# A change to a kernel

A Trainium2 kernel in raw Bass. Each change is traced through the code before it is run; then its result is given, and at the end why.

## The inputs

From the reference program:

~~~python
kernel_name = 'mk_flamingo_gated_d2_seqx_r8_715ac1'
~~~

The reference program's inputs, by name, type and shape:

~~~text
x: float32 [8, 128, 256]
ctx_2048: float32 [8, 128, 256]
g_xattn: float32 [2]
g_ffn: float32 [2]
L0_xattn_Wq: float32 [256, 256]
L0_xattn_bq: float32 [256]
L0_xattn_Wk: float32 [256, 256]
L0_xattn_bk: float32 [256]
L0_xattn_Wv: float32 [256, 256]
L0_xattn_bv: float32 [256]
L0_xattn_Wo: float32 [256, 256]
L0_xattn_bo: float32 [256]
L0_ffn_router_w: float32 [256, 8]
L0_ffn_gate_w: float32 [8, 256, 512]
L0_ffn_up_w: float32 [8, 256, 512]
L0_ffn_down_w: float32 [8, 512, 256]
L1_xattn_q_w: float32 [256, 256]
L1_xattn_q_b: float32 [256]
L1_xattn_k_w: float32 [256, 256]
L1_xattn_k_b: float32 [256]
L1_xattn_v_w: float32 [256, 256]
L1_xattn_v_b: float32 [256]
L1_xattn_k_img_w: float32 [256, 256]
L1_xattn_k_img_b: float32 [256]
L1_xattn_v_img_w: float32 [256, 256]
L1_xattn_v_img_b: float32 [256]
L1_xattn_o_w: float32 [256, 256]
L1_xattn_o_b: float32 [256]
L1_xattn_norm_q_w: float32 [256]
L1_xattn_norm_k_w: float32 [256]
L1_xattn_norm_k_img_w: float32 [256]
L1_ffn_ln1_w: float32 [256]
L1_ffn_ln2_w: float32 [256]
L1_ffn_wq: float32 [256, 2048]
L1_ffn_wk: float32 [256, 2048]
L1_ffn_wv: float32 [256, 2048]
L1_ffn_wo: float32 [2048, 256]
L1_ffn_gate_w: float32 [16, 256]
L1_ffn_eg_w: float32 [16, 176, 256]
L1_ffn_eu_w: float32 [16, 176, 256]
L1_ffn_ed_w: float32 [16, 256, 176]
L1_ffn_sg_w: float32 [352, 256]
L1_ffn_su_w: float32 [352, 256]
L1_ffn_sd_w: float32 [256, 352]
~~~

## The kernel

This version passes the check below. Parts that the changes do not touch are left out, as marked.

~~~python
from contextlib import ExitStack
import concourse.bass as bass
from concourse import mybir
F32 = mybir.dt.float32
F32R = mybir.dt.float32r
BF16 = mybir.dt.bfloat16
ALU = mybir.AluOpType
ACT = mybir.ActivationFunctionType
AX = mybir.AxisListType
B, S, D = 8, 128, 256
P = 128
T = B * S
C = D // P
XH, XD = 16, 16
AH, AD = 16, 128
E0, I0 = 8, 512
E1, I1, SI = 16, 176, 352
TOPK = 6
HALF = T // 2
# ... lines 20 to 22 left out
CTX = 4
SLOTS = T // P + E0 - 1
EW = 2 * C * I0 + I0 // P * D
SJ = -(-SI // P)
J1 = SJ + E1 * I1 // P
KEYS = [*range(B - CTX, B), *range(B - CTX)]
VEC = ["bv0", "bo0", "bk1", "bv1", "bo1", "nk1"]
COL = ["bk0", "bq0", "bq1", "nq1", "ln1", "ln2"]
class Chain:
    def __init__(self, eng, sem):
        self.eng, self.sem, self.base, self.n = eng, sem, 0, 0
    def link(self, ins):
        self.n += 1
        ins.then_inc(self.sem, 1)
        self.eng.wait_ge(self.sem, self.base + self.n)
# ... lines 38 to 40 left out
def after(eng, sem, n):
    if isinstance(n, int) and n <= 0:
        return
    eng.wait_ge(sem, n)
def build(nc, ctx_d, x_d, wx_d, vec_d, col_d, gate_d, rw0_d, rw1_d, moe0_d, moe1_d, attn_d, attnv_d, out_d):
    stack = ExitStack()
    with stack:
        def sb(name, shape, dt=F32, where=None):
            return (where or stack).enter_context(nc.sbuf_tensor(name, shape, dt))
        def sem(name):
            return stack.enter_context(nc.semaphore(name))
        PS = stack.enter_context(nc.psum_tensor("PS", [P, 8, 512], F32))
# ... lines 53 to 61 left out
        rank8 = sb("rank8", [P, E0])
        rw = sb("rw", [P, C, E0 + E1])
        tile_starts = sb("tile_starts", [P, B])
        upto = sb("upto", [P, E0, E0])
# ... lines 66 to 86 left out
        WE = sb("WE", [P, E0, EW], where=w0)
        FX = sb("FX", [P, B, D], where=w0)
        rT = sb("rT", [P, C, T], where=w0)
        class Xb:
            def __init__(m, n, where):
# ... lines 92 to 97 left out
                m.prob = [buf(f"prob{i}", XH, S) for i in range(2)]
                m.probT = buf("probT", XH, S)
                m.oT = buf("oT", 4, S)
                m.mx, m.rden, m.cx = buf("mx", XH), buf("rden", XH), buf("cx", XH, XD)
                if n == 0:
                    m.cT = [buf(f"cT{i}", C, S) for i in range(CTX)]
                    m.v17 = buf("v17", 3, XH, XD + 1)
                else:
                    m.sq = buf("sq", C, S)
        a = ExitStack()
# ... lines 108 to 121 stand in the diff
        route = sb("route", [P, B, E0], where=e)
        rexp = sb("rexp", [P, B, E0], where=e)
        hot = sb("hot", [P, B + 2, E0], where=e)
        sums_to = [sb(f"sums_to{n}", [P, 4 + B, E0], where=e) for n in (2, 4, 8)]
        rmax = sb("rmax", [P, B], where=e)
        rfirst = sb("rfirst", [P, B], where=e)
        place = sb("place", [P, B + 1, E0], where=e)
        more_than = sb("more_than", [P, E0, E0], where=e)
        tiles_of = sb("tiles_of", [P, E0], where=e)
        ends = sb("ends", [P, E0], where=e)
        starts = sb("starts", [P, E0], where=e)
        below = sb("below", [P, SLOTS, E0], where=e)
        posf = sb("posf", [P, B], where=e)
        pos = sb("pos", [P, B], mybir.dt.uint32, e)
        exf = sb("exf", [P, SLOTS], where=e)
# ... lines 137 to 142 stand in the diff
        tT = sb("tT", [P, C, T], where=l1)
        tTh = sb("tTh", [P, C, T], F32R, l1)
        tTl = sb("tTl", [P, C, T], F32R, l1)
        Z = sb("Z", [P, B, D], where=l1)
        araw = [sb(f"araw{i}", [P, 3 * D], where=l1) for i in range(2)]
        ah = [sb(f"ah{i}", [P, 3 * D], F32R, l1) for i in range(2)]
        al = [sb(f"al{i}", [P, 3 * D], F32R, l1) for i in range(2)]
        avraw = sb("avraw", [P, C, 2 * AD], where=l1)
        avh = sb("avh", [P, C, 2 * AD], F32R, l1)
        avl = sb("avl", [P, C, 2 * AD], F32R, l1)
# ... lines 153 to 201 left out
        class Xs:
            def __init__(s, n):
# ... lines 204 to 214 left out
                s.ctx_in = [sem(f"x{n}_ctx_in{i}") for i in range(CTX)]
        class f1:
# ... lines 217 to 233 left out
            w_in = [sem(f"f1_w_in{i}") for i in range(2)]
# ... lines 235 to 237 left out
            g_done = sem("f1_g_done")
            u_done = sem("f1_u_done")
# ... lines 240 to 247 left out
            tile_out = sem("f1_tile_out")
        xs = [Xs(0), Xs(1)]
        class Es:
            n_done, n_last, lg_done, ex_done, hot_done, place_done, pos_done = (
                sem("e_" + k) for k in ("n_done", "n_last", "lg_done", "ex_done", "hot_done", "place_done", "pos_done"))
            w_in, zero_in, scattered, ctx_in = (sem("e_" + k) for k in ("w_in", "zero_in", "scattered", "ctx_in"))
            gathered = [sem(f"e_gathered{b}") for b in range(B)]
            kv_done, kv_free, kms_done, krs_done = (sem("e_" + k) for k in ("kv_done", "kv_free", "kms_done", "krs_done"))
            k1_ready, kt_done, kt_free = (sem("e_" + k) for k in ("k1_ready", "kt_done", "kt_free"))
            xs_in = [sem("e_xs_in0"), sem("e_xs_in1")]
# ... lines 258 to 263 stand in the diff
        n_done, n_last, thi_done = (sem("n_" + k) for k in ("n_done", "n_last", "thi_done"))
        aw_in = [sem("aw_in0"), sem("aw_in1")]
        av_in, av_split = sem("av_in"), sem("av_split")
        aw_split, ring_done, ring_act, ring_dve, ahi_done = (
            sem(k) for k in ("aw_split", "ring_done", "ring_act", "ring_dve", "ahi_done"))
        masked, aexp_done, norm_done, wo_done = (sem(k) for k in ("masked", "aexp_done", "norm_done", "wo_done"))
        block = stack.enter_context(nc.Block())
        def pool_wait(pool, sm_, n):
            after(pool, sm_, n)
            if not isinstance(n, int):
                pool.sem_inc(pool_turns, 1)
        def barrier(eng, k):
            eng.drain().then_inc(phase_end, 1)
            eng.wait_ge(phase_end, 5 * k)
# ... lines 278 to 311 left out
        def head_product(pe, h, par, which, half, si, cs=range(C)):
# ... lines 313 to 326 left out
        def router_product(b):
            for c in range(C):
                m = nc.tensor.matmul(PS[:, 2, b * E0:(b + 1) * E0], rT[:, c, b * S:(b + 1) * S], rw[:, c, 0:E0], start=(c == 0), stop=(c == C - 1))
            return m
        def xattn_pe(pe, L):
            s, m_ = xs[L], xbs[L]
            half_of = {"K": (0, 0), "VQ"[1 - L]: (0, D), "VQ"[L]: (1, 0), "O": (1, D)}
            def weights(name, c, a0, a1):
                half, w0 = half_of[name]
                return WX[L][:, half, c, w0 + a0:w0 + a1]
# ... lines 337 to 352 left out
            def columns(name, b, src):
                out = bank(name, b)
                for o in range(C):
                    for c in range(C):
                        m = nc.tensor.matmul(out[:, o * P:(o + 1) * P], weights(name, c, o * P, (o + 1) * P), src[:, c, :], start=(c == 0), stop=(c == C - 1))
                m.then_inc(s.turn_done, 1)
            def rows(name, b, src):
                out = bank(name, b)
                for c in range(C):
                    m = nc.tensor.matmul(out[:, 0:D], src[:, c, :], weights(name, c, 0, D), start=(c == 0), stop=(c == C - 1))
                m.then_inc(s.turn_done, 1)
            def keys(b):
                pe.wait_ge(s.ctx_in[b % CTX], 16 * (b // CTX + 1))
                if b == 0:
                    pe.wait_ge(wx_in[0][0], 16)
                columns("K", b, m_.cT[b % CTX])
            def queries(b):
                read("xT", b)
                columns("Q", b, m_.xT)
# ... lines 372 to 421 left out
            def routed_turn(b):
                if b < MOST:
                    pe.wait_ge(Es.n_done, b + 1)
                else:
                    pe.wait_ge(Es.n_last, b - MOST + 1)
                rows_to_columns("F", b, FX[:, b, :])
            def input_turn(b):
                if b < MOST:
                    pe.wait_ge(n_done, b + 1)
                else:
                    pe.wait_ge(n_last, b - MOST + 1)
                rows_to_columns("F", b, FX[:, b, :])
            if L == 0:
# ... lines 435 to 437 left out
                for n in steps():
# ... lines 439 to 463 left out
                    if has(n + 2) and n not in (-2, 0):
                        rows("V", n + 2, m_.cT[(n + 2) % CTX])
# ... lines 466 to 532 left out
        def split_lo(lo, src, hi):
            return nc.vector.tensor_tensor(lo, src, hi.bitcast(F32), ALU.subtract)
        def xattn_act(act, L):
# ... lines 536 to 539 left out
            def copy(name, b, dst, n):
                nc.scalar.activation(dst, turn(name, b)[:, 0:n], ACT.Copy).then_inc(s.act_free, 1)
            def columns(name, b, dst):
                copy(name, b, dst[:, :, :].rearrange("p c s -> p (c s)"), D)
# ... lines 544 to 569 left out
            if L:
                for b in range(2):
                    act.wait_ge(Es.kt_free, KEYS.index(b) + 1)
                    for odd in range(2):
                        m = nc.scalar.activation(m_.k2T[b][:, :, odd, :], K1[:, b, :].rearrange("p (c s) -> p c s", c=C), ACT.Copy, scale=pair_rows[:, odd:odd + 1])
                    m.then_inc(s.keys_done, 1)
                key_columns(act, MOST, B)
# ... lines 577 to 579 left out
            def routed(b):
                nc.scalar.activation(rT[:, :, b * S:(b + 1) * S], turn("F", b)[:, 0:D].rearrange("p (c s) -> p c s", c=C), ACT.Copy).then_inc(s.act_free, 1)
            if L == 0:
                for n in steps():
# ... lines 584 to 587 left out
                    if has(n - 1):
                        columns("cxT", n - 1, m_.cxT)
# ... lines 590 to 609 left out
                    if n == -1:
                        columns("xT", 2, m_.xT)
# ... lines 612 to 614 left out
                    if has(n + 3) and n != -1:
                        columns("xT", n + 3, m_.xT)
                return
            for n in steps():
                if has(n + 2):
                    queries(n + 2)
                if has(n - 1):
                    columns("cxT", n - 1, m_.cxT)
# ... lines 623 to 625 left out
                if has(n + 3):
                    columns("xT", n + 3, m_.xT)
# ... lines 628 to 641 left out
        EARLY, MOST, FIRST = B // 2, B - 2, 2
        X_PARTS = [(0, FIRST), (FIRST, EARLY), (EARLY, B)]
        POWERS = [("ln1", 0, FIRST), ("ln1", FIRST, EARLY), *(("ln1", b, b + 1) for b in range(EARLY, B)), ("ln2", 0, EARLY), ("ln2", EARLY, MOST), ("ln2", MOST, MOST + 1), ("ln2", MOST + 1, B), ("ln3", 0, FIRST), ("ln3", FIRST, EARLY), ("ln3", EARLY, B),
                  ("ln4", 0, B)]
        INPUTS = [(0, 2), (2, 4), (4, MOST), (MOST, MOST + 1), (MOST + 1, B)]
# ... lines 647 to 665 left out
        def input_rows(eng, b):
            eng.wait_ge(in_power_done, 1 + [b0 <= b < b1 for b0, b1 in INPUTS].index(True))
            eng_ = nc.gpsimd if b < MOST else nc.vector
            eng_.tensor_scalar(FX[:, b, :], X[:, b, :], mv[:, b, 0:1], in_rstd[:, b:b + 1], ALU.subtract, ALU.mult).then_inc(n_done if b < MOST else n_last, 1)
        def input_high(act, b):
            act.wait_ge(xs[1].turn_done, turn_no[1]["F", b] + 1)
            for c in range(C):
                m = nc.scalar.activation(tTh[:, c, b * S:(b + 1) * S], turn_bank(1, "F", b)[:, c * P:(c + 1) * P], ACT.Copy, scale=col("ln1", c))
            m.then_inc(thi_done, 1)
        def input_low(dve, b):
            dve.wait_ge(thi_done, b + 1)
            for c in range(C):
                m = nc.vector.scalar_tensor_tensor(out=tTl[:, c, b * S:(b + 1) * S], in0=turn_bank(1, "F", b)[:, c * P:(c + 1) * P], scalar=col("ln1", c),
                                                   in1=tTh[:, c, b * S:(b + 1) * S].bitcast(F32), op0=ALU.mult, op1=ALU.subtract)
# ... lines 680 to 685 left out
        def ln_scale(out, src, b, eng=None):
            return (eng or nc.vector).tensor_scalar(out, src, mv[:, b, 0:1], rstd[:, b:b + 1], ALU.subtract, ALU.mult)
        def xattn_dve(dve, L, ch, rest_of_rows=None):
# ... lines 689 to 695 left out
            def softmax(b, g):
# ... lines 697 to 700 left out
                nc.vector.tensor_tensor(m_.prob[b % 2][:, 8 * g:8 * g + 8, :], sc, m8.unsqueeze(2).broadcast_to([P, 8, S]), ALU.subtract).then_inc(s.sub_done, 1)
# ... lines 702 to 707 left out
            def output(b):
# ... lines 709 to 716 left out
                elif L == 0 and b in (EARLY - 1, MOST - 1, MOST, B - 1):
# ... lines 718 to 721 left out
            if L == 0:
                for n in steps():
# ... lines 724 to 737 left out
                    if n == B - 1:
                        moments(ch, MOST, MOST + 1)
# ... lines 740 to 743 left out
                    if n == MOST - 1:
                        moments(ch, 0, EARLY)
                    if n == MOST:
                        moments(ch, EARLY, MOST)
                    if n == B - 1:
                        routed_row(MOST)
                moments(ch, MOST + 1, B)
                routed_row(B - 1)
                return
            for n in steps():
# ... lines 754 to 765 left out
                if n == B - 1:
                    input_rows(dve, MOST)
# ... lines 768 to 779 left out
        def routing_constants():
            for e in range(E0):
# ... lines 782 to 787 left out
            for e in range(E0):
                nc.gpsimd.memset(rank8[:, e:e + 1], float(E0 - e))
        def xattn_pool(pool, L):
# ... lines 791 to 822 left out
            for n in range(B):
# ... lines 824 to 836 left out
                if not L and n in (EARLY, MOST):
                    b0 = n // MOST * EARLY
# ... lines 839 to 849 left out
        def xattn_sp(sp):
            s = xs[0]
            def load(b):
                if b >= CTX:
                    sp.wait_ge(s.turn_done, turn_no[0]["V", b - CTX] + 1)
                sp.dma_start(xb0.cT[b % CTX][:, :, :], ctx_d[b]).then_inc(s.ctx_in[b % CTX], 16)
            def expert_weights(e):
                sp.dma_start(WE[:, e, :], moe0_d[e]).then_inc(Es.w_in, 16)
            def weights(i, half):
                sp.dma_start(WX[i][:, half, :, :], wx_d[i, half]).then_inc(wx_in[i][half], 16)
# ... lines 860 to 865 left out
            weights(0, 0)
            sp.dma_start(gates[:, :], gate_d.partition_broadcast(P)).then_inc(gate_in, 16)
            rows(1)
            weights(0, 1)
# ... lines 870 to 874 left out
            sp.dma_start(rw[:, :, 0:E0], rw0_d).then_inc(late_in, 16)
            sp.dma_start(rw[:, :, E0:E0 + E1], rw1_d).then_inc(late_in, 16)
            sp.dma_start(vecs[:, 2:, :].rearrange("p a d -> p (a d)"), vec_d[2 * D:].partition_broadcast(P)).then_inc(late_in, 16)
            for half in range(2):
                weights(1, half)
            for b in range(CTX, B):
                expert_weights(2 * (b - CTX))
                load(b)
                expert_weights(2 * (b - CTX) + 1)
# ... lines 884 to 887 left out
        def loop_tiles(eng, body, j0=0, last=0):
# ... lines 889 to 891 left out
            with eng.Fori(0, n - last) as i:
# ... lines 893 to 908 left out
        def moe_pe(pe):
            s = f1
            pe.wait_ge(late_in, 48)
            def logits():
                pe.wait_ge(s.t_done, 2 * C)
                for c in range(C):
                    for g in range(4):
                        m = nc.tensor.matmul(PS[32 * g:32 * g + E1, 3, 0:2 * S], rw[:, c, E0:], tT[:, c, 2 * S * g:2 * S * (g + 1)], start=(c == 0), stop=(c == C - 1))
# ... lines 917 to 935 left out
            def product(u, half, par, mat, opening=False):
                after(pe, (s.silu_done, s.a_done)[mat], u)
                t0 = half * HALF
                for c in range(C):
                    if opening:
                        pe.wait_ge(s.tlo, c + 1)
                    w0 = mat * D + c * P
                    m = three(pe, PS[:, mat, :], wh[par][:, w0:w0 + P], wl[par][:, w0:w0 + P],
                              tTh[:, c, t0:t0 + HALF], tTl[:, c, t0:t0 + HALF], c == 0, c == C - 1)
                m.then_inc((s.g_done, s.u_done)[mat], 1)
# ... lines 946 to 975 left out
            def tile(j, par, cnt):
                pe.wait_ge(s.w_split, 4 * j + 2)
                for half in range(2):
                    u = 2 * j + half
                    for mat in range(2):
                        if not (is_first(j) and half == 0):
                            product(u, half, par, mat)
                        if is_first(j) and half and mat == 0:
                            logits_back()
                    if half and is_last_tile(j):
                        sums_in_rows(0)
                        down_in_rows(u - 1, 0, par, 4 * j + 4)
                    elif half:
                        down(u - 1, 0, par, 4 * j + 4)
                    elif not is_first(j):
                        down(u - 1, 1, 1 - par, 4 * j)
                if isinstance(j, int) and j == SJ - 2:
                    pe.wait_ge(s.cw_done, 1)
                    for b in range(B):
                        m = nc.tensor.transpose(PS[0:E1, 2 + b // 4, b % 4 * S:(b % 4 + 1) * S], cw[:, b, :], ident[:, :])
                    m.then_inc(s.ct_done, 1)
# ... lines 997 to 999 left out
        def moe_act(act):
# ... lines 1001 to 1007 left out
            for half in range(2):
                for c in range(C):
                    act.wait_ge(s.t_done, C * half + c + 1)
                    nc.scalar.activation(tTh[:, c, half * HALF:(half + 1) * HALF], tT[:, c, half * HALF:(half + 1) * HALF], ACT.Copy).then_inc(s.thi, 1)
            def tile(j, par, cnt):
                for half in range(2):
                    if is_first(j) and half:
                        act.wait_ge(s.lg_out, 1)
                        nc.scalar.activation(pr[:, :, :], lg[:, :, :], ACT.Exp).then_inc(s.ex_done, 1)
                    u = 2 * j + half
                    act.wait_ge(s.g_done, u + 1)
                    after(act, s.a_done, u - 1)
                    nc.scalar.activation(act_s[half][:, :], PS[:, 0, :], ACT.Silu).then_inc(s.silu_done, 1)
                    if is_first(j) and half == 0:
                        act.wait_ge(s.lgt_done, 1)
                        nc.scalar.activation(lgT[:, :], PS[:, 3, 0:2 * S], ACT.Copy).then_inc(s.lgt_ready, 1)
                    if is_last_tile(j):
                        act.wait_ge(s.d_done, u - 1)
                        for c in range(C):
                            nc.scalar.activation(yT[:, c, half * HALF:(half + 1) * HALF], acc(half, c), ACT.Copy).then_inc(s.y_out, 1)
                    act.wait_ge(s.h_done, u + 1)
                    after(act, s.d_done, u - 1)
                    nc.scalar.activation(hhh[half][:, :], hh[half][:, :], ACT.Copy).then_inc(s.hi_done, 1)
                if isinstance(j, int) and j == SJ - 2:
                    act.wait_ge(s.ct_done, 1)
                    for half in range(2):
                        nc.scalar.activation(cwT[:, half * HALF:(half + 1) * HALF], PS[0:E1, 2 + half, :], ACT.Copy).then_inc(s.cwt_ready, 1)
            loop_tiles(act, tile, 0, 1)
        def moe_dve(dve, ch):
# ... lines 1037 to 1039 left out
            def unit(u, half, shared, loads=None):
                dve.wait_ge(s.u_done, u + 1)
# ... lines 1042 to 1053 left out
                split_lo(hhl[half][:, :], hh[half][:, :], hhh[half][:, :]).then_inc(s.lo_done, 1)
            def logits():
# ... lines 1056 to 1059 left out
                v.tensor_tensor(lg[:, :, :].rearrange("p (g k) e -> p g k e", k=2), scores, most.unsqueeze(3).broadcast_to([P, 4, 2, E1]), ALU.subtract).then_inc(s.lg_out, 1)
# ... lines 1061 to 1076 left out
            def weights():
                ch.link(v.tensor_reduce(red[:, :], wk[:, :, :], AX.X, ALU.add))
                ch.link(v.reciprocal(red[:, :], red[:, :]))
                v.tensor_tensor(cw[:, :, :], wk[:, :, :], wide(red[:, :]), ALU.mult).then_inc(s.cw_done, 1)
# ... lines 1081 to 1089 left out
            for half in range(2):
# ... lines 1091 to 1094 left out
                for c in range(C):
                    dve.wait_ge(s.thi, C * half + c + 1)
                    split_lo(tTl[:, c, cols_], tT[:, c, cols_], tTh[:, c, cols_]).then_inc(s.tlo, 1)
            for u, steps_ in enumerate(((logits,), (probabilities, largest), (chosen, weights), (), (), ())):
# ... lines 1099 to 1104 left out
        def moe_pool(pool):
            s = f1
            def split(j, par, a0, a1, k):
                nc.gpsimd.tensor_copy(wh[par][:, a0:a1], wraw[par][:, a0:a1]).then_inc(s.w_split, 1)
                pool_wait(pool, s.w_split, 4 * j + k + 1)
                nc.gpsimd.tensor_tensor(wl[par][:, a0:a1], wraw[par][:, a0:a1], wh[par][:, a0:a1].bitcast(F32), ALU.subtract).then_inc(s.w_split, 1)
            def tile(j, par, cnt):
                pool_wait(pool, s.w_in[par], 16 * cnt + 16)
                early = isinstance(j, int) and j < 2
                if not early:
                    pool_wait(pool, s.u_done, 2 * j - 2)
                split(j, par, 0, 2 * D, 0)
                if not early:
                    pool_wait(pool, s.d_done, 2 * j - 2)
                split(j, par, 2 * D, 3 * D, 2)
# ... lines 1120 to 1125 left out
        def moe_sp(sp):
            s = f1
            def weights(j):
                after(sp, s.w_split, 4 * j - 4)
                sp.dma_start(wraw[j % 2][:, :], moe1_d[j]).then_inc(s.w_in[j % 2], 16)
# ... lines 1131 to 1139 left out
            for j in range(SJ + 2):
                weights(j)
# ... lines 1142 to 1144 left out
            for r in range(J1 - SJ):
                token_weights(r)
                if r + SJ + 2 < J1:
                    weights(r + SJ + 2)
        def slots(eng, body):
            for j in range(3):
                body(j, j % 2, (j - 3) // 2 if j % 2 else (j - 4) // 2)
            pairs = (SLOTS - 5) // 2
            with eng.Fori(0, pairs) as i:
                body(2 * i + 3, 1, i)
                body(2 * i + 4, 0, i)
            for j in (SLOTS - 2, SLOTS - 1):
                body(j, j % 2, pairs)
        def is_last(j):
            return isinstance(j, int) and j == SLOTS - 1
        def is_first(j):
            return isinstance(j, int) and j == 0
        def is_second(j):
            return isinstance(j, int) and j == 1
        def tile_rows(d, j):
            return d.rearrange("(j p) n -> j p n", p=P)[bass.ds(j, 1), :, :].rearrange("a p n -> (a p) n")
        def ffn_pe(pe):
# ... lines 1167 to 1169 left out
            def keys_values(i):
                b = KEYS[i]
                after(pe, s.kv_free, 2 * i - 4 if i < MOST else 0)
                for c in range(C):
                    src = xb0.cT[b % CTX][:, c, :] if i < CTX else rT[:, c, b * S:(b + 1) * S]
                    m = nc.tensor.matmul(kv_bank(i), src, WX[1][:, 0, c, :], start=(c == 0), stop=(c == C - 1))
                m.then_inc(s.kv_done, 1)
# ... lines 1177 to 1179 left out
            keys_values(0)
            fill(2, 0)
            pe.wait_ge(s.hot_done, 1)
            pl = PS[:, 3, 0:(B + 1) * E0].rearrange("p (b e) -> p b e", e=E0)
# ... lines 1184 to 1186 left out
            keys_values(1)
            pe.wait_ge(s.place_read, 1)
            keys_values(2)
            pe.wait_ge(s.perm_done, 1)
            for c in range(C):
                for b in range(B):
                    m = nc.tensor.matmul(PS[:, 5, c * P:(c + 1) * P], FX[:, b, c * P:(c + 1) * P], perm[:, b, :], start=(b == 0), stop=(b == B - 1))
            m.then_inc(s.xt_done, 1)
            keys_values(3)
            def columns(par, loads):
                pe.wait_ge(s.xs_in[par], 16 * loads)
# ... lines 1198 to 1207 stand in the diff
                for k in range(I0 // P):
                    m = nc.tensor.transpose(PS[:, 4, k * P:(k + 1) * P], hs[:, k * P:(k + 1) * P], ident[:, :])
                m.then_inc(s.ht_done, 1)
            def down(j, par):
                e = pe.value_load(ex[0:1, bass.ds(j, 1)], min_val=0, max_val=E0 - 1)
                pe.wait_ge(s.ht_ready, j + 1)
                w = WE[:, bass.ds(e, 1), 2 * C * I0:EW].rearrange("p a (k n) -> p (a k) n", n=D)
                for k in range(I0 // P):
# ... lines 1216 to 1226 stand in the diff
                    keys_values(5)
                    down(0, 0)
                    pe.wait_ge(s.kv_free, 2 * MOST)
                    columns(1, 1)
                    return
                if not is_second(j):
# ... lines 1233 to 1239 stand in the diff
            pe.wait_ge(s.w_in, 16 * E0)
            slots(pe, tile)
            turn_hidden(SLOTS - 1)
            down(SLOTS - 1, (SLOTS - 1) % 2)
            for i in range(MOST, B):
                keys_values(i)
            for i in range(B):
                if i == MOST:
                    pe.wait_ge(s.kt_free, 3)
                    fill(15, 2)
                pe.wait_ge(s.k1_ready, 1 if i < MOST else 2)
                after(pe, s.kt_free, i - 3)
# ... lines 1252 to 1257 stand in the diff
                nc.scalar.activation(K1[:, KEYS[i], :], PS[:, i % 4, 0:D], ACT.Copy).then_inc(Es.kt_free, 1)
        def ffn_act(act):
            s = Es
            act.wait_ge(s.lg_done, 1)
            nc.scalar.activation(rexp[:, :, :].rearrange("p b e -> p (b e)"), PS[:, 2, 0:B * E0], ACT.Exp, scale=-1.0).then_inc(s.ex_done, 1)
            def columns(j, par):
                act.wait_ge(s.xt_done, j + 1)
                nc.scalar.activation(xsT[par][:, :, :].rearrange("p c s -> p (c s)"), PS[:, 5, 0:D], ACT.Copy).then_inc(s.xt_ready, 1)
            def hidden_columns(j):
# ... lines 1267 to 1280 stand in the diff
            key_columns(act, 0, MOST)
        def kv_bank(i):
            return PS[:, (1, 7, 3)[i % 3] if i < MOST else 4 + i - MOST, :]
        def normalise_keys(dve, i0, i1, group):
            dve.wait_ge(Es.krs_done, group)
            for i in range(i0, i1):
                b = KEYS[i]
                m = nc.vector.scalar_tensor_tensor(out=K1[:, b, :], in0=K1[:, b, :], scalar=krs8[:, i:i + 1], in1=vec("nk1"), op0=ALU.mult, op1=ALU.mult)
            m.then_inc(Es.k1_ready, 1)
# ... lines 1290 to 1295 left out
        def ffn_dve(dve, ch):
# ... lines 1297 to 1310 left out
            ch.link(v.tensor_tensor(rexp[:, :, :], route[:, :, :], rmax[:, :].unsqueeze(2).broadcast_to([P, B, E0]), ALU.is_equal))
            ch.link(v.tensor_tensor(rexp[:, :, :], rexp[:, :, :], rank8[:, :].unsqueeze(1).broadcast_to([P, B, E0]), ALU.mult))
            ch.link(v.tensor_reduce(rfirst[:, :], rexp[:, :, :], AX.X, ALU.max))
            tokens_hot = hot[:, 1:B + 1, :]
            v.tensor_tensor(tokens_hot, rexp[:, :, :], rfirst[:, :].unsqueeze(2).broadcast_to([P, B, E0]), ALU.is_equal).then_inc(s.hot_done, 1)
# ... lines 1316 to 1321 left out
            v.tensor_copy(place[:, :, :].rearrange("p b e -> p (b e)"), PS[:, 3, 0:(B + 1) * E0]).then_inc(s.place_read, 1)
            dve.wait_ge(s.place_read, 1)
            ch.link(v.tensor_tensor(more_than[:, :, :], place[:, B, :].unsqueeze(2).broadcast_to([P, E0, B]),
                                    tile_starts[:, :].unsqueeze(1).broadcast_to([P, E0, B]), ALU.is_gt))
            ch.link(v.tensor_reduce(tiles_of[:, :], more_than[:, :, :], AX.X, ALU.add))
            ch.link(v.tensor_tensor(more_than[:, :, :], upto[:, :, :], tiles_of[:, :].unsqueeze(1).broadcast_to([P, E0, E0]), ALU.mult))
            ch.link(v.tensor_reduce(starts[:, :], more_than[:, :, :], AX.X, ALU.add))
            ch.link(v.tensor_tensor(place[:, 0:B, :], place[:, 0:B, :], starts[:, :].unsqueeze(1).broadcast_to([P, B, E0]), ALU.add))
# ... lines 1330 to 1335 left out
            ch.link(v.tensor_tensor(below[:, :, :], ends[:, :].unsqueeze(1).broadcast_to([P, SLOTS, E0]),
                                    tile_ids[:, :].unsqueeze(2).broadcast_to([P, SLOTS, E0]), ALU.is_le))
            ch.link(v.tensor_reduce(exf[:, :], below[:, :, :], AX.X, ALU.add))
            ch.link(v.tensor_scalar(exf[:, :], exf[:, :], float(E0 - 1), None, ALU.min))
            v.tensor_copy(ex[:, :], exf[:, :]).then_inc(s.experts_done, 1)
            def keys_values(i0, i1, done=True):
                for i in range(i0, i1):
                    b = KEYS[i]
                    dve.wait_ge(s.kv_done, i + 1)
                    v.tensor_tensor(K1[:, b, :], kv_bank(i)[:, 0:D], vec("bk1"), ALU.add).then_inc(s.kv_free, 1)
                    v.tensor_tensor(V1[:, b, :, 0:XD], kv_bank(i)[:, D:2 * D].rearrange("p (h d) -> p h d", d=XD),
                                    vec("bv1").rearrange("p (h d) -> p h d", d=XD), ALU.add).then_inc(s.kv_free, 1)
                    dve.wait_ge(s.kv_free, 2 * i + 1)
                    m = mean_square(K1[:, b, :], kjunk[:, :], kms8[:, i:i + 1])
                    if i < i1 - 1 or not done:
                        ch.link(m)
                if done:
                    m.then_inc(s.kms_done, 1)
            def output_rows(j, par, stores):
# ... lines 1355 to 1371 stand in the diff
            keys_values(MOST, B)
        def ffn_pool(pool):
            s = Es
            pool.wait_ge(s.n_done, MOST)
            pool.wait_ge(s.n_last, B - MOST)
            pool.wait_ge(s.zero_in, 16)
# ... lines 1378 to 1387 stand in the diff
                nc.gpsimd.indirect_dma_start(FX[:, b, :], None, ys_d, bass.IndirectOffsetOnAxis(pos[:, b:b + 1], 0)).then_inc(s.gathered[b], 16)
                if b == FIRST:
                    keys_power(MOST, B, 2)
                if b == FIRST + 1:
                    power(pool, "ln3")
                if b == FIRST + 3:
                    power(pool, "ln3", FIRST)
        def ffn_sp(sp):
            s = Es
            def load(j, par):
                sp.dma_start(xs_s[par][:, :], tile_rows(xs_d, j)).then_inc(s.xs_in[par], 16)
            def store(j, par):
                sp.wait_ge(s.y_ready, j + 1)
                sp.dma_start(tile_rows(ys_d, j), y_s[par][:, :]).then_inc(s.y_out[par], 16)
            def tile(j, par, i):
                if not is_first(j) and not (isinstance(j, int) and j + 2 >= SLOTS):
                    sp.wait_ge(s.xt_done, j + 1)
                    load(j + 2, par)
                if not is_first(j):
                    store(j - 1, 1 - par)
            sp.wait_ge(s.lg_done, 1)
            rest = B - CTX
# ... lines 1410 to 1415 stand in the diff
            store(SLOTS - 1, (SLOTS - 1) % 2)
        PRE_RING, PER_RING, PRE_RA, PRE_RD, PER_R = 8, 12, 6, 2, 6
        LOOPS = (AH - 4) // 4
        def attn_pe(pe):
            def proj(h, par, which, half, si):
                head_product(pe, h, par, which, half, si)
            def values(k, si):
                value_product(pe, k, si)
            def pairs(lhs, rhs, half, si):
                for t in range(4):
                    a0 = half * HALF + t * S
                    m = nc.tensor.matmul(PS[:, si % 4, t * S:(t + 1) * S], lhs[:, a0:a0 + S], rhs[:, a0:a0 + S], start=True, stop=True)
# ... lines 1428 to 1517 left out
        def attn_act(act):
            def copy(dst, half, r, si, done):
                act.wait_ge(ring_done, r + 1)
                nc.scalar.activation(dst[:, half * HALF:(half + 1) * HALF], PS[:, si % 4, :], ACT.Copy).then_inc(done, 1)
# ... lines 1522 to 1527 left out
            def values(k, place, r, si):
                act.wait_ge(ring_done, r + 1)
                nc.scalar.activation(v4[:, place:place + 2, 2 * k * S:(2 * k + 2) * S].rearrange("p s (t d) -> p s t d", d=AD),
                                     PS[:, si % 4, :].rearrange("p (t s d) -> p s t d", s=2, d=AD), ACT.Copy).then_inc(ring_act, 1)
# ... lines 1532 to 1548 left out
            input_high(act, MOST)
# ... lines 1550 to 1562 left out
        def attn_dve(dve, ch):
# ... lines 1564 to 1567 left out
            def low_part(h, half, si):
                dve.wait_ge(ahi_done, 2 * h + half + 1)
                cols = slice(half * HALF, (half + 1) * HALF)
                split_lo(oTl[:, cols], PS[:, si % 4, :], oTh[:, cols]).then_inc(ring_dve, 1)
# ... lines 1572 to 1612 left out
        def attn_pool(pool):
            def split(h, par, dst, src, n, k):
                nc.gpsimd.tensor_copy(ah[par][:, dst:dst + n], araw[par][:, src:src + n]).then_inc(aw_split, 1)
                pool_wait(pool, aw_split, 4 * h + k + 1)
                nc.gpsimd.tensor_tensor(al[par][:, dst:dst + n], araw[par][:, src:src + n], ah[par][:, dst:dst + n].bitcast(F32), ALU.subtract).then_inc(aw_split, 1)
            def value_weights(m):
                pool_wait(pool, av_in, 16 * m + 16)
                if isinstance(m, int) and m == 1:
                    pool_wait(pool, ring_done, PRE_RING)
                elif not (isinstance(m, int) and m == 0):
                    pool_wait(pool, ring_done, PRE_RING + (2 * m - 3) * PER_RING + 10)
                nc.gpsimd.tensor_copy(avh[:, :, :], avraw[:, :, :]).then_inc(av_split, 1)
                pool_wait(pool, av_split, 2 * m + 1)
                nc.gpsimd.tensor_tensor(avl[:, :, :], avraw[:, :, :], avh[:, :, :].bitcast(F32), ALU.subtract).then_inc(av_split, 1)
            def head(h, par, cnt, first=False, pair=None):
                pool_wait(pool, aw_in[par], 16 * cnt + 16)
                if not first:
                    pool_wait(pool, ring_done, PRE_RING + (h - 2) * PER_RING - 4)
# ... lines 1631 to 1633 left out
                if not first:
                    pool_wait(pool, wo_done, h - 1)
# ... lines 1636 to 1657 left out
        def attn_sp(sp):
            def load(par, src):
                sp.dma_start(araw[par][:, :], src).then_inc(aw_in[par], 16)
            def load_values(m):
                after(sp, av_split, 2 * m)
                sp.dma_start(avraw[:, :, :].rearrange("p c n -> p (c n)"), attnv_d[bass.ds(m, 1), :, :].rearrange("a p n -> (a p) n")).then_inc(av_in, 16)
            def load_heads(i):
                for par in range(2):
                    sp.wait_ge(aw_split, 4 * (2 * i + par) - 4)
                    load(par, attn_d[bass.ds(2 * i + par, 1), :, :].rearrange("a p n -> (a p) n"))
# ... lines 1668 to 1688 left out
        def _(pool):
# ... lines 1690 to 1704 left out
            power(pool, "ln2", MOST)
            power(pool, "ln2", MOST + 1)
# ... lines 1707 to 1732 left out
        def _(dve):
# ... lines 1734 to 1767 left out
            for b in range(B - 1):
                add_experts(dve, ch, b)
                if b == FIRST - 1:
                    moments(ch, 0, FIRST)
                    normalise_keys(dve, MOST, B, 2)
# ... lines 1773 to 1787 left out
def kernel(**inputs):
# ... lines 1789 to 1792 left out
    def columns(m):
        return m.reshape(C, P, -1).transpose(1, 0, 2)
    def cross(k, v, q, o):
        return np.stack([columns(np.concatenate([m.T for m in two], axis=1)) for two in ((k, v), (q, o))])
    def expert_tiles(gate, up, down, J):
        pad = ((0, J * P - gate.shape[0]), (0, 0))
        g, u, d = (np.pad(m, pad) for m in (gate, up, down))
        cols = [m.reshape(J, P, C, P).transpose(0, 3, 2, 1).reshape(J, P, D) for m in (g, u)]
        return np.concatenate(cols + [d.reshape(J, P, D)], axis=2)
    def by_partition(w):
        return w.reshape(E0, -1, P, w.shape[2]).transpose(0, 2, 1, 3).reshape(E0, P, -1)
    heads = [a["L1_ffn_" + k].reshape(C, P, AH, AD).transpose(2, 1, 0, 3).reshape(AH, P, D) for k in ("wq", "wk")]
    arrays = {
# ... lines 1806 to 1814 left out
        "rw0": columns(a["L0_ffn_router_w"]),
        "rw1": columns(a["L1_ffn_gate_w"].T),
# ... lines 1817 to 1830 left out
~~~

## The check

Each version is built for the chip and then run in the instruction-level simulator with its race detector on. The run must end, and the outputs must be finite and agree with the reference within bounds. A version can fail by a data race, a semaphore race, a deadlock, NaN or inf, wrong values, a read of memory that it has not written, or a refusal by the build. The simulator fills memory that was never written with NaN and refuses most reads of bytes that still belong to an earlier tile.

## Change 1, to the kernel above

~~~diff
--- before.py
+++ after.py
@@ -108,14 +108,10 @@
         xb0 = Xb(0, a)
         a.close()
         e = ExitStack()
-        xs_s = [sb(f"xs_s{i}", [P, D], where=e) for i in range(2)]
-        xsT = [sb(f"xsT{i}", [P, C, P], where=e) for i in range(2)]
+        xsT = [sb(f"xsT{i}", [P, C, P], F32R, e) for i in range(2)]
         gs2 = sb("gs", [P, 2, I0], where=e)
         gs = [gs2[:, i, :] for i in range(2)]
         perm = gs2[:, :, :].rearrange("p a n -> p (a n)").rearrange("p (b s) -> p b s", b=B)
-        hs = sb("hs", [P, I0], where=e)
-        hT = sb("hT", [P, I0 // P, P], where=e)
-        y_s = [sb(f"y_s{i}", [P, D], where=e) for i in range(2)]
         kms8 = sb("kms8", [P, B], where=e)
         krs8 = sb("krs8", [P, B], where=e)
         kjunk = sb("kjunk", [P, D], where=e)
@@ -137,6 +133,13 @@
         ex = sb("ex", [P, SLOTS], mybir.dt.int32, e)
         K1 = sb("K1", [P, B, D], where=e)
         V1 = sb("V1", [P, B, XH, XD + 1], where=e)
+        xsTl = [sb(f"xsTl{i}", [P, C, P], F32R, e) for i in range(2)]
+        wgh = [sb(f"wgh{i}", [P, C, I0], F32R, e) for i in range(2)]
+        xs_s = [sb(f"xs_s{i}", [P, D], where=e) for i in range(2)]
+        hs = sb("hs", [P, I0], where=e)
+        hT = sb("hT", [P, I0 // P, P], where=e)
+        y_s = [sb(f"y_s{i}", [P, D], where=e) for i in range(2)]
+        wgl = [sb(f"wgl{i}", [P, C, I0], F32R, e) for i in range(2)]
         e.close()
         w0.close()
         l1 = ExitStack()
@@ -258,6 +261,8 @@
             y_out = [sem("e_y_out0"), sem("e_y_out1")]
             xt_done, xt_ready, g_done, u_done, silu_done = (sem("e_" + k) for k in ("xt_done", "xt_ready", "g_done", "u_done", "silu_done"))
             place_read, ids_done, perm_done, h_ready, ht_done, ht_ready, d_done, y_ready = (sem("e_" + k) for k in ("place_read", "ids_done", "perm_done", "h_ready", "ht_done", "ht_ready", "d_done", "y_ready"))
+            xt_low, w_high = sem("e_xt_low"), sem("e_w_high")
+            w_low = [sem(f"e_w_low{i}") for i in range(2)]
             sums_done, experts_done, zeroed = sem("e_sums_done"), sem("e_experts_done"), sem("e_zeroed")
         z_done = sem("z_done")
         in_stats, in_power_done = sem("in_stats"), sem("in_power_done")
@@ -1198,10 +1203,17 @@
                 for c in range(C):
                     m = nc.tensor.transpose(PS[:, 5, c * P:(c + 1) * P], xs_s[par][:, c * P:(c + 1) * P], ident[:, :])
                 m.then_inc(s.xt_done, 1)
-            def up(e, par, mat, done):
-                w = WE[:, bass.ds(e, 1), mat * C * I0:(mat + 1) * C * I0].rearrange("p a (c n) -> p (a c) n", c=C)
+            def up(j, par, mat, done):
+                out = PS[:, 2 * mat + par, :]
                 for c in range(C):
-                    m = nc.tensor.matmul(PS[:, 2 * mat + par, :], xsT[par][:, c, :], w[:, c, :], start=(c == 0), stop=(c == C - 1))
+                    pe.wait_ge(s.w_high, 4 * j + 2 * mat + c + 1)
+                    nc.tensor.matmul(out, xsT[par][:, c, :], wgh[mat][:, c, :], start=(c == 0), stop=False)
+                    if mat == 0 and c == 0:
+                        pe.wait_ge(s.xt_low, j + 1)
+                    nc.tensor.matmul(out, xsTl[par][:, c, :], wgh[mat][:, c, :], start=False, stop=False)
+                for c in range(C):
+                    pe.wait_ge(s.w_low[(mat + c) % 2], 2 * j + mat + 1)
+                    m = nc.tensor.matmul(out, xsT[par][:, c, :], wgl[mat][:, c, :], start=False, stop=(c == C - 1))
                 m.then_inc(done, 1)
             def turn_hidden(j):
                 pe.wait_ge(s.h_ready, j + 1)
@@ -1216,11 +1228,10 @@
                     m = nc.tensor.matmul(PS[:, 6 + par, 0:D], hT[:, k, :], w[:, k, :], start=(k == 0), stop=(k == I0 // P - 1))
                 m.then_inc(s.d_done, 1)
             def tile(j, par, i):
-                e = pe.value_load(ex[0:1, bass.ds(j, 1)], min_val=0, max_val=E0 - 1)
                 pe.wait_ge(s.xt_ready, j + 1)
-                up(e, par, 0, s.g_done)
+                up(j, par, 0, s.g_done)
                 if is_first(j):
-                    up(e, par, 1, s.u_done)
+                    up(j, par, 1, s.u_done)
                     pe.wait_ge(s.ctx_in, 16 * C)
                     keys_values(4)
                     turn_hidden(0)
@@ -1233,7 +1244,7 @@
                     turn_hidden(j - 1)
                 if not is_last(j):
                     columns(1 - par, i + 3 - par)
-                up(e, par, 1, s.u_done)
+                up(j, par, 1, s.u_done)
                 if not is_second(j):
                     down(j - 1, 1 - par)
             pe.wait_ge(s.experts_done, 1)
@@ -1252,6 +1263,11 @@
                 for c in range(C):
                     m = nc.tensor.transpose(PS[:, i % 4, c * P:(c + 1) * P], K1[:, KEYS[i], c * P:(c + 1) * P], ident[:, :])
                 m.then_inc(s.kt_done, 1)
+        def expert_columns(e, mat, c):
+            a0 = (mat * C + c) * I0
+            return WE[:, bass.ds(e, 1), a0:a0 + I0].rearrange("p a n -> p (a n)")
+        def low_weights(eng, e, mat, c, done):
+            eng.tensor_tensor(wgl[mat][:, c, :], expert_columns(e, mat, c), wgh[mat][:, c, :].bitcast(F32), ALU.subtract).then_inc(done, 1)
         def key_columns(act, i0, i1):
             for i in range(i0, i1):
                 act.wait_ge(Es.kt_done, i + 1)
@@ -1267,14 +1283,33 @@
                 act.wait_ge(s.ht_done, j + 1)
                 nc.scalar.activation(hT[:, :, :].rearrange("p k s -> p (k s)"), PS[:, 4, :], ACT.Copy).then_inc(s.ht_ready, 1)
             def tile(j, par, i):
+                e = None if is_last(j) else expert(j + 1)
                 act.wait_ge(s.g_done, j + 1)
                 nc.scalar.activation(gs[par][:, :], PS[:, par, :], ACT.Silu).then_inc(s.silu_done, 1)
                 if is_first(j):
+                    weights(e, 0)
+                    act.wait_ge(s.u_done, 1)
+                    weights(e, 1)
                     hidden_columns(0)
-                elif not is_second(j):
+                    columns(1, 1)
+                    return
+                if not is_second(j):
                     hidden_columns(j - 1)
                 if not is_last(j):
                     columns(j + 1, 1 - par)
+                    weights(e, 0)
+                    act.wait_ge(s.u_done, j + 1)
+                    weights(e, 1)
+            def expert(j):
+                return act.value_load(ex[0:1, bass.ds(j, 1)], min_val=0, max_val=E0 - 1)
+            def weights(e, mat):
+                for c in range(C):
+                    nc.scalar.activation(wgh[mat][:, c, :], expert_columns(e, mat, c), ACT.Copy).then_inc(s.w_high, 1)
+            act.wait_ge(s.experts_done, 1)
+            act.wait_ge(s.w_in, 16 * E0)
+            e = expert(0)
+            weights(e, 0)
+            weights(e, 1)
             columns(0, 0)
             slots(act, tile)
             hidden_columns(SLOTS - 1)
@@ -1355,17 +1390,46 @@
                 dve.wait_ge(s.d_done, j + 1)
                 after(dve, s.y_out[par], 16 * stores)
                 v.tensor_copy(y_s[par][:, :], PS[:, 6 + par, 0:D]).then_inc(s.y_ready, 1)
+            def low_columns(j, par):
+                dve.wait_ge(s.xt_ready, j + 1)
+                split_lo(xsTl[par][:, :, :].rearrange("p c s -> p (c s)"), PS[:, 5, 0:D], xsT[par][:, :, :].rearrange("p c s -> p (c s)")).then_inc(s.xt_low, 1)
+            def expert(j):
+                return dve.value_load(ex[0:1, bass.ds(j, 1)], min_val=0, max_val=E0 - 1)
+            def low_gates(j, e):
+                for c in range(C if is_first(j) else 1):
+                    dve.wait_ge(s.w_high, 4 * j + c + 1)
+                    low_weights(v, e, 0, c, s.w_low[c])
+            def low_ups(j, e):
+                for c in range(0 if is_first(j) else 1, C):
+                    dve.wait_ge(s.w_high, 4 * j + c + 3)
+                    low_weights(v, e, 1, c, s.w_low[1 - c])
             def tile(j, par, i):
+                e = None if is_last(j) else expert(j + 1)
+                if not is_first(j) and not is_last(j):
+                    low_columns(j + 1, 1 - par)
                 dve.wait_ge(s.u_done, j + 1)
                 dve.wait_ge(s.silu_done, j + 1)
                 v.tensor_tensor(hs[:, :], gs[par][:, :], PS[:, 2 + par, :], ALU.mult).then_inc(s.h_ready, 1)
+                if not is_last(j):
+                    low_gates(j + 1, e)
                 if is_first(j):
                     keys_values(4, MOST)
                     output_rows(0, 0, 0)
+                    low_columns(1, 1)
+                    low_ups(1, e)
                     normalise_keys(dve, 0, MOST, 1)
-                elif not is_second(j):
+                    return
+                if not is_second(j):
                     output_rows(j - 1, 1 - par, i + 1)
-            keys_values(0, 4, False)
+                if not is_last(j):
+                    low_ups(j + 1, e)
+            dve.wait_ge(s.experts_done, 1)
+            e = expert(0)
+            low_gates(0, e)
+            keys_values(0, 1, False)
+            low_columns(0, 0)
+            low_ups(0, e)
+            keys_values(1, 4, False)
             slots(dve, tile)
             output_rows(SLOTS - 1, (SLOTS - 1) % 2, (SLOTS - 1) // 2)
             dve.wait_ge(s.kms_done, 1)
@@ -1378,10 +1442,23 @@
             pool.wait_ge(s.pos_done, 1)
             for b in range(B):
                 nc.gpsimd.indirect_dma_start(xs_d, bass.IndirectOffsetOnAxis(pos[:, b:b + 1], 0), FX[:, b, :], None).then_inc(s.scattered, 16)
+            def low_parts(j):
+                e = pool.value_load(ex[0:1, bass.ds(j, 1)], min_val=0, max_val=E0 - 1)
+                pool_wait(pool, s.w_high, 4 * j + 2)
+                low_weights(nc.gpsimd, e, 0, 1, s.w_low[1])
+                pool_wait(pool, s.w_high, 4 * j + 3)
+                low_weights(nc.gpsimd, e, 1, 0, s.w_low[1])
+            def tile(j, par, i):
+                if not is_last(j):
+                    low_parts(j + 1)
+                if is_first(j):
+                    keys_power(0, MOST, 1)
             def keys_power(b0, b1, group):
                 pool.wait_ge(s.kms_done, group)
                 nc.gpsimd.tensor_tensor(krs8[:, b0:b1], kms8[:, b0:b1], mhalf[:, b0:b1], ALU.pow).then_inc(s.krs_done, 1)
-            keys_power(0, MOST, 1)
+            pool.wait_ge(s.experts_done, 1)
+            pool.wait_ge(s.u_done, 1)
+            slots(pool, tile)
             for par in range(2):
                 pool.wait_ge(s.y_out[par], 16 * ((SLOTS + 1 - par) // 2))
             for b in range(B):
@@ -1410,6 +1487,7 @@
             for c in range(C):
                 sp.dma_start(rT[:, c, 0:rest * S].rearrange("p (b s) -> p b s", b=rest), ctx_d[0:rest, :, c, :].rearrange("b p s -> p b s")).then_inc(s.ctx_in, 16)
             sp.wait_ge(s.scattered, 16 * B)
+            sp.wait_ge(s.kv_done, CTX)
             load(1, 1)
             load(2, 0)
             slots(sp, tile)
~~~

### Trace

1. The hunks, in order.
 - Scope `e`: `xs_s`, `hs`, `hT`, `y_s` leave the front, and `xsT` becomes F32R. After `V1` come `xsTl`, `wgh`, `xs_s`, `hs`, `hT`, `y_s`, `wgl`.
 - Semaphores `xt_low`, `w_high`, `w_low[0..1]` are added.
 - PE `up` takes `j` and multiplies high and low F32R parts into bank `2*mat+par`. The PE's `value_load` in `tile` goes.
 - `expert_columns` and `low_weights` are added.
 - ACT copies weights to `wgh` and counts `w_high`.
 - DVE forms `xsTl` from bank 5 and parts of `wgl`.
 - Pool forms the rest of `wgl`, and `keys_power(0, MOST, 1)` moves into its tile 0.
 - SP waits for `kv_done` 4 before it loads `xs_s`.

2. Layout in bytes per partition, from the start of `e`. `xsT` 2048, `gs2` 4096, `kms8`/`krs8` 64 and `kjunk` 1024 give 7232. The routing buffers through `ex` add 3352, giving about 10584. `K1` ends at about 18776, `V1` at 27480, `xsTl` at 29528, `wgh` at 37720, `xs_s` at 39768, `hs` at 41816, `hT` at 43864, `y_s` at 45912 and `wgl` at about 54104, to within a few bytes. In the old layout `V1` ended at about 35672.

3. Does a new buffer land on live `cT`? `xb0` is in the closed scope `a`, yet `keys_values(0..3)` still reads `xb0.cT`. The printed buffers before it take 16384+8192+2048+64+64+1024 = 27776, plus those in left-out lines 92 to 97. Those hold at least `xT`, `cxT` and `k2T`, but their total is not printed. If it is about 10 KB, `cT` covers about 4 KB from roughly 37.7 KB, under `xs_s` and `hs`. The added `sp.wait_ge(s.kv_done, CTX)` protects exactly `xs_s`. `hs`, `hT` and `y_s` are written after `u_done` 1 or later, behind all four products on the PE. `wgh` and `wgl` are written earlier and rely on lying on either side. The deciding lines are left out, so this stays a risk and not a finding.

4. Space. `WE` 98304, `FX` 8192, `rT` 8192 and `e` about 54104 make about 168792. Known permanent buffers (two `WX` of 8192, `X` 8192, `vecs` 6144) bring about 199.5 KB in decimal, against about 212,800 bytes. Most of the remaining permanent buffers are not printed, so no total can be formed.

5. `w_high` counts. ACT alone increments it: 1 to 4 for tile 0, then 4(j+1)+1..2 after `g_done` j+1 and +3..4 after `u_done` j+1. PE waits for `4 * j + 2 * mat + c + 1`: 1,2,3,4 for tile 0, 5..8 for tile 1, 29..32 for tile 7, 57..60 for tile 14. All are reached, since `weights` is skipped only at j=14.

6. `w_low` counts. In tile 0 DVE does all four: gate c0 on [0], gate c1 on [1], up c0 on [1], up c1 on [0]. Both reach 2. From tile 1 on, DVE keeps gate c0 and up c1 on [0], and Pool does gate c1 and up c0 on [1]. PE waits for 2j+1 and then 2j+2 on each. Could DVE's and Pool's increments of [1] mix? Pool first passes `pool.wait_ge(s.u_done, 1)`, and `u_done` 1 follows PE's wait for `w_low[1]` at 2. The change of owner is ordered.

7. Overwrites of `wgh`. `wgh[0]` is rewritten after `g_done` j+1. The product that gives it waited on both low parts, so the DVE and Pool reads of `wgh[0]` are also over. `wgh[1]` follows `u_done` j+1 in the same way. `wgl[0]` c1 on Pool waits for `w_high` 4(j+1)+2, behind ACT's wait on `g_done`. Its `wgl[1]` c0 waits for 4(j+1)+3, behind `u_done`. DVE passes `u_done` itself. No reader remains.

8. Bank 5 and `xsTl`. ACT copies bank 5, then DVE reads it after `xt_ready`, so the two reads do not coincide. PE next writes bank 5 in `columns` inside tile j, after `pe.wait_ge(s.xt_low, j + 1)`. DVE writes `xsTl[1-par]` for j+1 in tile j. Its last reader was tile j-1's up product, and DVE waited for that `u_done` one tile earlier. At the end, `kv_bank(7)` is bank 5, used after tile 14's reads.

9. Start-up deadlock? ACT waits for `experts_done` and `w_in` 128, copies the weights, then runs `columns(0, 0)`. DVE runs `low_gates(0)`, `keys_values(0, 1)`, then waits for `xt_ready` 1. PE gives `xt_done` 1 before `keys_values(3)`, whose wait is `kv_free` 2, met by that one key. PE then reaches tile 0; DVE gives `xt_low` 1 and the up parts, then keys 1 to 3. `keys_values(4)` needs `kv_free` 4 and `keys_values(5)` needs 6; both come from keys 1 and 2.

10. Tile 0 further. DVE gives `h_ready` 1, then waits for `w_high` 5, which ACT gives without needing DVE. Keys 4 and 5 bring `kv_free` to 12, PE runs `columns(1, 1)`, ACT gives `xt_ready` 2, and DVE gives `xt_low` 2. Pool passes `w_high` 6 and 7, then `kms_done` 1, and gives `krs_done` 1 for `normalise_keys`. The circle is open.

11. Middle tile 7. PE: gate, turn 6, columns 8, up, down 6. DVE waits for `xt_ready` 9, which needs ACT after `g_done` 8 and `ht_done` 7; `h_ready` 7 came in DVE's tile 6. `low_ups(8)` waits for `w_high` 36, given after `u_done` 8. Tile 14 has no next load, and `expert(14)` in tile 13 stays inside the 15 slots.

12. Do unsynchronised reads appear? `ex` is read on ACT, DVE and Pool, each after `experts_done`. DVE and Pool never wait for `w_in`, but each waits for `w_high`, which ACT gives after `act.wait_ge(s.w_in, 16 * E0)`. SBUF data is on both inputs of the subtraction and starts at partition 0, so the quadrant rule in the Trainium skill's VectorE page is not touched.

13. Operands. Every `up` product now has F32R on both sides, written by ACT, DVE or Pool, as `tTh`, `tTl` and `wl` are. Pool touches no PSUM here. The bank has one `start=True` at c=0 and `stop` on the last, with 512 fp32 columns. `p (a n)` merges a dimension of size 1, like the `p (a k) n` view in `down`. The values are hi·hi + lo·hi + hi·lo, so only lo·lo is dropped.

14. `K1` and `V1` move 8192 bytes lower. They stay live into layer 1, where `l1` buffers reuse addresses. Which early writes reach that range is in left-out lines, so this also stays open.

15. Weighing. Every count, reuse and start-up chain in print closes. The riskiest access is ACT's early write of `wgh` and DVE's of `wgl` beside live `cT`. The SP line closes only `xs_s`, though the order of the new buffers fits a layout chosen around `cT`. The forecast is a pass; a data race from an overlay comes next.

Verdict before the run: it passes the check (chance of passing: 77 in 100).

### Result

The version passed the check. It also gave the right result on a Trainium2 chip.

## Why change 1 passed

A near version failed with a semaphore race:

~~~text
SemaphoreRace: Pool (I-504) increments semaphore 233:e_w_low1 from 2 to 3 and is not ordered after PE (I-3149)'s wait for it >= 2, which can be met by DVE (I-6181) (incremented it to 2) and also by this update: on hardware the wait may pass after either.
~~~

From that version to this one:

~~~diff
--- before.py
+++ after.py
@@ -1458,4 +1458,5 @@
                 nc.gpsimd.tensor_tensor(krs8[:, b0:b1], kms8[:, b0:b1], mhalf[:, b0:b1], ALU.pow).then_inc(s.krs_done, 1)
             pool.wait_ge(s.experts_done, 1)
+            pool.wait_ge(s.u_done, 1)
             slots(pool, tile)
             for par in range(2):
~~~

The easiest place to break is `w_low[1]`, whose incrementing engine changes. For tile 0, DVE makes both increments: gate part 1, then up part 0 through `low_ups(0, e)`. From tile 1 on, Pool makes them. PE waits for `2 * j + mat + 1`, so 1 and then 2 in tile 0.

In the near version Pool entered `slots` after `experts_done` alone. Its first increment needs only `w_high` 6. ACT gives that after `g_done` 1, which says nothing about PE's wait for 2. The message names this pair: Pool takes `e_w_low1` from 2 to 3, not ordered after PE's wait for 2, which DVE's increment was meant to meet. Had Pool's increment come before DVE's second, PE could have read `wgl[1][:, 0, :]` before DVE finished it (by the code; not run on a chip).

The added `pool.wait_ge(s.u_done, 1)` closes this. `u_done` 1 is attached to the last up matmul, behind that wait on PE. The rule: an increment by another engine that a wait did not count but could be met by must be ordered after that wait, or after the increments that the wait counted.

The trace in hindsight. The forecast was right. Step 6 decided it: `pool.wait_ge(s.u_done, 1)`, and "`u_done` 1 follows PE's wait for `w_low[1]` at 2". Recounted, tile 0's up product waits for `w_low[1]` at 2 with c = 0, before its last matmul.



Step 3 rested on left-out buffers of `Xb` and a guessed 10 KB, step 4 on a partial space sum, and step 14 on left-out layer 1 writes. The passing run settles these three for the checker: the build found space, and no race was reported over `cT`, `K1` or `V1`. The chip run gave the right result.

To carry over. When the increments of one semaphore pass from one engine to another, check that the new engine's first increment is ordered, for every wait that the old engine's increments were meant to meet, after that wait or after the increments that it counted.
